# A change to a kernel

A Trainium2 kernel in raw Bass. Each change is traced through the code before it is run; then its result is given, and at the end why.

## The inputs

From the reference program:

~~~python
kernel_name = 'mk_early_fusion_d1_tok_img512_r4_22b54b'
~~~

The reference program's inputs, by name, type and shape:

~~~text
x: float32 [8, 3, 112, 112]
txt: float32 [8, 128, 128]
L0_tok_W_patch: float32 [768, 128]
L0_tok_b_patch: float32 [128]
L0_tok_pos_embed: float32 [1, 49, 128]
L0_tok_W_coord: float32 [128, 8]
L0_tok_b_coord: float32 [8]
L0_tok_W_spinor: float32 [128, 4]
L0_tok_b_spinor: float32 [4]
L0_tok_W_embed: float32 [8, 128]
L0_tok_b_embed: float32 [128]
L0_tok_ln_gamma: float32 [128]
L0_tok_ln_beta: float32 [128]
L0_tok_W_out: float32 [128, 128]
L0_tok_b_out: float32 [128]
L0_attn_W_qkv: float32 [128, 384]
L0_attn_b_qkv: float32 [384]
L0_attn_W_out: float32 [128, 128]
L0_attn_b_out: float32 [128]
L0_attn_decay_logits: float32 [8]
L0_attn_ln_g: float32 [128]
L0_attn_ln_b: float32 [128]
L0_ffn_attn_w: float32 [128, 1]
L0_ffn_attn_b: float32 [1]
L0_ffn_gate_w: float32 [128, 8]
L0_ffn_gate_b: float32 [8]
L0_ffn_w1: float32 [8, 128, 512]
L0_ffn_b1: float32 [8, 512]
L0_ffn_w2: float32 [8, 512, 128]
L0_ffn_b2: float32 [8, 128]
~~~

## The kernel

This version passes the check below. Parts that the changes do not touch are left out, as marked.

~~~python
from contextlib import ExitStack
import numpy as np
import concourse.bass as bass
from concourse import mybir
F32 = mybir.dt.float32
I32 = mybir.dt.int32
U32 = mybir.dt.uint32
ALU = mybir.AluOpType
ACT = mybir.ActivationFunctionType
AX_X = mybir.AxisListType.X
BATCH, CHANNELS, IMAGE, PATCH = 8, 3, 112, 16
GRID = IMAGE // PATCH
PATCHES = GRID * GRID
PATCH_DIM = CHANNELS * PATCH * PATCH
PATCH_CHUNKS = PATCH_DIM // 128
TEXT = 128
D = 128
COORDS, SPINOR = 8, 4
SPINOR_AT = 32
SEQ = PATCHES + TEXT
COLS = BATCH * SEQ
TOK_COLS = BATCH * PATCHES
TOK_HALF = TOK_COLS // 2
HEADS = 8
HEAD = D // HEADS
EXPERTS, HIDDEN, TOP = 8, 512, 2
HID_CHUNKS = HIDDEN // 128
EPS = 1e-5
PER = 2
GROUPS = BATCH // PER
GC = PER * SEQ
BANK = 512
LO = 128
HI = SEQ - LO
UNITS = BATCH * TOP
WARM_UPS = 10
LATE_GROUPS = (GROUPS - 2, GROUPS - 1)
TEXT_A, TEXT_B, IMG_A, IMG_B = range(4)
SET_COLS = (BATCH // 2 * TEXT, BATCH // 2 * TEXT, TOK_HALF, TOK_HALF)
SET_AT = [sum(SET_COLS[:n]) for n in range(5)]
MATS = [("center", D), ("ones_mean", D), ("coord_spinor", D), ("pos", PATCHES), ("embed", D), ("spinor_sum", D), ("tok_out", D), ("qkv", 3 * D), ("attn_out", D), ("gate", EXPERTS),
# ... lines 42 to 44 left out
VECS = ["b_patch", "b_coord_spinor", "b_embed", "tok_gamma", "tok_beta", "b_tok_out", "b_q", "b_k", "b_attn_out",
        "decay", "attn_gamma", "attn_beta", "pool_w", "pool_b"]
EARLY = 6
AT = {}
for _name, _n in MATS[:EARLY] + [(_v, 1) for _v in VECS] + MATS[EARLY:]:
    AT[_name] = (sum(n for _, n in AT.values()), _n)
PARAM_COLS = sum(n for _, n in AT.values())
EARLY_COLS = AT[MATS[EARLY][0]][0]
W1_AT, W2_AT, B1_AT, B2_AT = 0, HIDDEN, 2 * HIDDEN, 2 * HIDDEN + HID_CHUNKS
EXPERT_COLS = B2_AT + 1
def build(nc, patches, text, w_patch, params, experts, out):
    ctx = ExitStack()
    with ctx:
        def sb(name, shape, dt=F32):
            return ctx.enter_context(nc.sbuf_tensor(name, shape, dt))
        def sem(name):
            return ctx.enter_context(nc.semaphore(name))
# ... lines 62 to 117 left out
        expert_of = sb("expert_of", [1, UNITS], I32)
# ... lines 119 to 123 left out
        ps = ctx.enter_context(nc.psum_tensor("ps", [128, 8 * BANK], F32))
        def P(name):
            at, n = AT[name]
            return prm[:, at:at + n]
        def bank(k, n=GC, rows=slice(0, 128), at=0):
            return ps[rows, k * BANK + at:k * BANK + at + n]
        def hi_rows(n):
            return slice(64 * n, 64 * n + HI)
        def gcols(t, g):
            return t[:, g * GC:(g + 1) * GC]
        def bcols(t, b):
            return t[:, b * SEQ:(b + 1) * SEQ]
        def rcols(t, b):
            return t[:, bass.ds(b * SEQ, SEQ)]
        LO_A, LO_B, TAIL, HIGH, VALUE, AV, POST_X, POST_Y = range(8)
        OUT_BANKS = (VALUE, AV)
        GATE_AT = PER * SEQ
        SPREAD_AT = GATE_AT + EXPERTS
        def post_x(g):
            return VALUE if g == GROUPS - 1 else POST_X
        def post_y(g):
            return AV if g == GROUPS - 1 else POST_Y
        SET_BANKS = ((4, 5, 5, 4), (6, 7, 7, 6), (1, 0, 0, 1), (3, 2, 2, 3))
        def set_view(t, s):
            half = s % 2
            by_batch = t[:, :].rearrange("p (b l) -> p b l", b=BATCH)[:, half * BATCH // 2:(half + 1) * BATCH // 2, :]
            return by_batch[:, :, 0:PATCHES] if s >= IMG_A else by_batch[:, :, PATCHES:SEQ]
        def shaped(flat):
            return flat.rearrange("p (b l) -> p b l", b=BATCH // 2)
        def out_place(u, k):
            if isinstance(u, int) and u < 2:
                return bank(POST_Y, SEQ, at=u * SEQ)
            return bank(OUT_BANKS[k % 2], SEQ)
        def set_bank(s, which):
            return bank(SET_BANKS[s][which], SET_COLS[s])
        def dense(t, s):
            return t[:, SET_AT[s]:SET_AT[s + 1]]
        def set_decay(t, s):
            part = t[:, 0:PATCHES] if s >= IMG_A else t[:, PATCHES:SEQ]
            return part.unsqueeze(1).to_broadcast([128, BATCH // 2, part.shape[1]])
        def tok_bank(a, which):
            return bank(2 * a + which, TOK_HALF)
# ... lines 166 to 212 left out
        out_var_done = sem("out_var_done")
        out_log = sem("out_log")
        out_rstd_ready = sem("out_rstd_ready")
        h1_centered = sem("h1_centered")
# ... lines 217 to 261 left out
        gate_bcast_done = sem("gate_bcast_done")
        gates_ready = sem("gates_ready")
        w_fixed = sem("w_fixed")
        block = ctx.enter_context(nc.Block())
# ... lines 266 to 290 left out
            def decay(s, what):
                if what == "q":
                    pool.wait_ge(q_elu_ready[s], 1)
                    nc.gpsimd.tensor_tensor(set_view(q_dec, s), shaped(dense(q_pos, s)), set_decay(decay_q, s),
                                            ALU.mult).then_inc(q_dec_ready[s], 1)
                else:
                    pool.wait_ge(k_elu_ready[s], 1)
                    nc.gpsimd.tensor_tensor(set_view(k_dec, s), shaped(dense(k_pos, s)), set_decay(decay_k, s),
                                            ALU.mult).then_inc(k_dec_ready[s], 1)
            def multiply_sums(g):
                pool.wait_ge(q_dec_ready[TEXT_A + g // 2], 1)
                pool.wait_ge(q_dec_ready[IMG_A + g // 2], 1)
                pool.wait_ge(k_sum_ready, PER * (g + 1))
                nc.gpsimd.tensor_tensor(gcols(qk_sum, g), gcols(q_dec, g), gcols(k_sum, g),
                                        ALU.mult).then_inc(qk_sum_ready, 1)
# ... lines 306 to 319 left out
        def _(act):
# ... lines 321 to 326 left out
            def square_of_set(s):
                act.wait_ge(ln1_centered[s], 1)
                nc.scalar.activation(dense(sq1, s), set_bank(s, 0), ACT.Square).then_inc(ln1_squared[s], 1)
            def rstd_of_set(s):
                act.wait_ge(ln1_var_done[s], 1)
                nc.scalar.activation(dense(sq1, s), set_bank(s, 1), ACT.Ln, bias=eps_col[:, 0:1])\
                    .then_inc(ln1_log[s], 1)
                act.wait_ge(ln1_log[s], 1)
                nc.scalar.activation(dense(rstd1, s), dense(sq1, s), ACT.Exp, scale=-0.5)\
                    .then_inc(ln1_rstd_ready[s], 1)
            def q_parts(s):
                act.wait_ge(q_done[s], 1)
                nc.scalar.activation(dense(q_exp, s), set_bank(s, 2), ACT.Exp, bias=P("b_q"))\
                    .then_inc(q_parts_ready[s], 1)
                nc.scalar.activation(dense(q_pos, s), set_bank(s, 2), ACT.Relu, bias=P("b_q"))\
                    .then_inc(q_parts_ready[s], 1)
            def k_parts(s):
                act.wait_ge(k_done[s], 1)
                nc.scalar.activation(dense(k_exp, s), set_bank(s, 3), ACT.Exp, bias=P("b_k"))\
                    .then_inc(k_parts_ready[s], 1)
                if s in (TEXT_B, IMG_B):
                    nc.scalar.activation(dense(k_pos, s), set_bank(s, 3), ACT.Relu, bias=P("b_k"))\
                        .then_inc(k_parts_ready[s], 1)
            def decays():
                act.wait_ge(setup_vec, 7)
                nc.scalar.activation(lam[:, 4:5], lam[:, 3:4], ACT.Ln).then_inc(setup_act, 1)
                act.wait_ge(setup_act, 2)
                nc.scalar.mul(lam[:, 5:6], lam[:, 4:5], -1.0).then_inc(setup_act, 1)
                act.wait_ge(setup_act, 3)
                act.wait_ge(params_loaded, 16)
                nc.scalar.activation(decay_q[:], P("position"), ACT.Exp, scale=lam[:, 4:5]).then_inc(decay_ready, 1)
                nc.scalar.activation(decay_k[:], P("position"), ACT.Exp, scale=lam[:, 5:6]).then_inc(decay_ready, 1)
            def spinor_square(a):
                rows = slice(SPINOR_AT, SPINOR_AT + SPINOR)
                act.wait_ge(coords_done, a + 1)
                act.wait_ge(setup_vec, 4)
                nc.scalar.activation(coord_spin[rows, a, :], bank(2 * a + 1, TOK_HALF, rows), ACT.Square,
                                     bias=P("b_coord_spinor")[rows, :]).then_inc(spinor_ready, 1)
            def manifold_bias(a):
                act.wait_ge(manifold_done, a + 1)
                nc.scalar.activation(manifold[:, a, :], tok_bank(a, 0), ACT.Identity, bias=P("b_embed"))\
                    .then_inc(manifold_ready, 1)
            def tok_square(a):
                act.wait_ge(tok_centered, a + 1)
                nc.scalar.activation(tok_sq[:, a, :], tok_bank(a, 0), ACT.Square).then_inc(tok_squared, 1)
            def tok_rstds(a):
                act.wait_ge(tok_var_done, a + 1)
                nc.scalar.activation(tok_log[:, a, :], tok_bank(a, 1), ACT.Ln, bias=eps_col[:, 0:1])\
                    .then_inc(tok_log_ready, 1)
                act.wait_ge(tok_log_ready, a + 1)
                nc.scalar.activation(tok_rstd[:, a, :], tok_log[:, a, :], ACT.Exp, scale=-0.5)\
                    .then_inc(tok_rstd_ready, 1)
# ... lines 379 to 403 left out
            def den_reciprocal(g):
                act.wait_ge(den_done, g + 1)
                nc.scalar.activation(gcols(den_log, g), bank(POST_X + g % 2), ACT.Ln, bias=eps_col[:, 1:2])\
                    .then_inc(den_log_ready, 1)
                act.wait_ge(den_log_ready, g + 1)
                nc.scalar.activation(gcols(rden, g), gcols(den_log, g), ACT.Exp, scale=-1.0)\
                    .then_inc(rden_ready, 1)
            def copy_tail(b):
                act.wait_ge(tail_done, b + 1)
                if b >= 2:
                    act.wait_ge(av_done, b - 1)
                nc.scalar.activation(s_lo[b % 2][:, :, LO:SEQ],
                                     bank(TAIL, HEADS * HI).rearrange("p (a l) -> p a l", a=HEADS),
                                     ACT.Copy).then_inc(tail_copied, 1)
            def square_out(g):
                act.wait_ge(out_done, g + 1)
                nc.scalar.activation(sq2[:, g % 2, :], bank(post_x(g)), ACT.Square, bias=out_stat[:, 3:4])\
                    .then_inc(out_squared, 1)
            def rstd_out(g):
                act.wait_ge(out_var_done, g + 1)
                nc.scalar.activation(sq2[:, g % 2, :], bank(post_y(g)), ACT.Ln, bias=eps_col[:, 0:1])\
                    .then_inc(out_log, 1)
                act.wait_ge(out_log, g + 1)
                nc.scalar.activation(rstd2[:, g % 2, :], sq2[:, g % 2, :], ACT.Exp, scale=-0.5)\
                    .then_inc(out_rstd_ready, 1)
            def square_h1(g):
                act.wait_ge(h1_centered, g + 1)
                nc.scalar.activation(sq2[:, g % 2, :], bank(post_x(g)), ACT.Square).then_inc(h1_squared, 1)
            def rstd_h1(g):
                act.wait_ge(h1_var_done, g + 1)
                nc.scalar.activation(sq2[:, g % 2, :], bank(post_y(g)), ACT.Ln, bias=eps_col[:, 0:1])\
                    .then_inc(h1_log, 1)
                act.wait_ge(h1_log, g + 1)
                nc.scalar.activation(rstd2[:, g % 2, :], sq2[:, g % 2, :], ACT.Exp, scale=-0.5)\
                    .then_inc(h1_rstd_ready, 1)
            def exp_pool(g):
                act.wait_ge(score_bias_ready, g + 1)
                for b in (PER * g, PER * g + 1):
                    nc.scalar.activation(bcols(pool_exp, b), bank(post_x(g), SEQ, at=(b % PER) * SEQ), ACT.Exp,
                                         bias=score_bias[:, b:b + 1], accum_out=exp_sum[:, b:b + 1])\
                        .then_inc(pool_exp_ready, 1)
            def gelu_hidden(u, k):
                if not isinstance(u, int) or u >= 2:
                    act.wait_ge(down_done, u - 1)
                for c in range(HID_CHUNKS):
                    if c % 2 == 0:
                        act.wait_ge(up_done, u * 2 + (c // 2 + 1))
                    nc.scalar.activation(hid[k % 2][:, c, :], bank(2 * (k % 2) + c // 2, SEQ, at=(c % 2) * SEQ),
                                         ACT.Gelu, bias=w_fix[k][:, B1_AT + c:B1_AT + c + 1]).then_inc(hid_ready, 1)
            def exp_gate(g):
                act.wait_ge(gate_shift_ready, g + 1)
                nc.scalar.activation(gl[:, g, 2, :], gl[:, g, 0, :], ACT.Exp, bias=gl[:, g, 1, 0:1],
                                     accum_out=gl[:, g, 1, 1:2]).then_inc(gate_exp_ready, 1)
# ... lines 457 to 491 left out
            def gelu_out(u, k):
                act.wait_ge(down_done, u + 1)
                if not isinstance(u, int) or u >= 2:
                    act.wait_ge(acc_ready, u - 1)
                if isinstance(u, int) and u == 0:
                    act.wait_ge(gate_logits_ready, GROUPS)
                nc.scalar.activation(eo[k % 2], out_place(u, k), ACT.Gelu,
                                     bias=w_fix[k][:, B2_AT:B2_AT + 1]).then_inc(eo_ready, 1)
# ... lines 500 to 509 left out
        def _(dve):
# ... lines 511 to 524 left out
            def projection_weights():
                dve.wait_ge(params_loaded, 16)
                dve.reduce_sum(out_stat[:, 0:1], P("attn_out"), axis=AX_X).then_inc(w_out_step, 1)
                dve.tensor_scalar(pool_w128[:], ones[:, 0:128], P("pool_w"), None, ALU.mult).then_inc(w_out_step, 1)
                dve.wait_ge(w_out_step, 2)
                dve.tensor_scalar(out_stat[:, 1:2], out_stat[:, 0:1], 1.0 / D, None, ALU.mult)\
                    .then_inc(w_out_step, 1)
                dve.wait_ge(w_out_step, 3)
                dve.tensor_scalar(w_out_c[:], P("attn_out"), out_stat[:, 1:2], None, ALU.subtract)\
                    .then_inc(w_out_step, 1)
            def projection_bias():
                dve.wait_ge(v_done, 1)
                dve.tensor_tensor(out_stat[:, 3:4], P("b_attn_out"), bank(VALUE, 1, at=2 * D), ALU.subtract)\
                    .then_inc(w_out_step, 1)
            def decay_tables():
                dve.wait_ge(decay_ready, 2)
                dve.tensor_scalar(decay_q[:], decay_q[:], float(HEAD) ** -0.5, None, ALU.mult)\
                    .then_inc(decay_ready, 1)
                dve.wait_ge(decay_ready, 3)
                dve.tensor_tensor(decay_heads[:], decay_q[:, 0:PATCHES].unsqueeze(1).to_broadcast([128, HEADS, PATCHES]),
                                  P("head_mask").unsqueeze(2).to_broadcast([128, HEADS, PATCHES]), ALU.mult)\
                    .then_inc(decay_ready, 1)
            def add_positions(a):
                dve.wait_ge(early_params_loaded, 16)
                dve.wait_ge(embed_done, a + 1)
                dve.scalar_tensor_tensor(out=shaped(x_tok[:, a, :]), in0=shaped(tok_bank(a, 0)), scalar=P("b_patch"),
                                         in1=P("pos").unsqueeze(1).to_broadcast([128, BATCH // 2, PATCHES]),
                                         op0=ALU.add, op1=ALU.add).then_inc(x_ready, 1)
            def coordinates(a):
                dve.wait_ge(coords_done, a + 1)
                dve.tensor_scalar(coord_spin[0:COORDS, a, :], bank(2 * a + 1, TOK_HALF, slice(0, COORDS)),
                                  P("b_coord_spinor")[0:COORDS, :], None, ALU.add).then_inc(coords_ready, 1)
            def enhance(a):
                dve.wait_ge(manifold_ready, a + 1)
                dve.tensor_tensor(manifold[:, a, :], manifold[:, a, :], tok_bank(a, 1), ALU.mult)\
                    .then_inc(enh_mul, 1)
                dve.wait_ge(enh_mul, a + 1)
                dve.tensor_tensor(x_enh[:, a, :], manifold[:, a, :], x_tok[:, a, :], ALU.add)\
                    .then_inc(enh_ready, 1)
            def tok_normalize(a):
                dve.wait_ge(tok_rstd_ready, a + 1)
                dve.scalar_tensor_tensor(out=tok_n[:, a, :], in0=tok_bank(a, 0), scalar=P("tok_gamma"),
                                         in1=tok_rstd[:, a, :], op0=ALU.mult, op1=ALU.mult).then_inc(tok_mul, 1)
                dve.wait_ge(tok_mul, a + 1)
                dve.tensor_scalar(tok_n[:, a, :], tok_n[:, a, :], P("tok_beta"), None, ALU.add)\
                    .then_inc(tok_normed, 1)
            def tokens_out(a):
                dve.wait_ge(tok_out_done, a + 1)
                dve.tensor_scalar(set_view(h, IMG_A + a), shaped(tok_bank(a, 0)), P("b_tok_out"), None,
                                  ALU.add).then_inc(tok_in_h, 1)
            def normalize_set(s):
                dve.wait_ge(ln1_rstd_ready[s], 1)
                dve.tensor_tensor(set_view(xn, s), shaped(set_bank(s, 0)), shaped(dense(rstd1, s)),
                                  ALU.mult).then_inc(ln1_normed[s], 1)
            def elu_q(s):
                dve.wait_ge(q_parts_ready[s], 2)
                dve.scalar_tensor_tensor(out=dense(q_pos, s), in0=dense(q_exp, s), scalar=1.0, in1=dense(q_pos, s),
                                         op0=ALU.min, op1=ALU.add).then_inc(q_elu_ready[s], 1)
            def spread_heads(s, n):
                heads = slice(4 * n, 4 * n + 4)
                by_batch = q_heads[:, heads, :].rearrange("p h (b l) -> p h b l", b=BATCH)
                half = slice((s - IMG_A) * BATCH // 2, (s - IMG_A + 1) * BATCH // 2)
                dve.wait_ge(q_elu_ready[s], 1)
                for b in range(half.start, half.stop):
                    at = (b - half.start) * PATCHES
                    dve.tensor_tensor(by_batch[:, :, b, 0:PATCHES],
                                      dense(q_pos, s)[:, at:at + PATCHES].unsqueeze(1).to_broadcast([128, 4, PATCHES]),
                                      decay_heads[:, heads, :], ALU.mult).then_inc(q_heads_spread[s - IMG_A], 1)
            def elu_k(s):
                if s in (TEXT_B, IMG_B):
                    dve.wait_ge(k_parts_ready[s], 2)
                else:
                    dve.wait_ge(k_parts_ready[s], 1)
                    dve.tensor_scalar(dense(k_pos, s), set_bank(s, 3), P("b_k"), 0.0, ALU.add, ALU.max)\
                        .then_inc(k_pos_ready[s], 1)
                    dve.wait_ge(k_pos_ready[s], 1)
                dve.scalar_tensor_tensor(out=dense(k_pos, s), in0=dense(k_exp, s), scalar=1.0, in1=dense(k_pos, s),
                                         op0=ALU.min, op1=ALU.add).then_inc(k_elu_ready[s], 1)
            def decay_queries(s):
                dve.wait_ge(q_elu_ready[s], 1)
                dve.tensor_tensor(set_view(q_dec, s), shaped(dense(q_pos, s)), set_decay(decay_q, s),
                                  ALU.mult).then_inc(q_dec_ready[s], 1)
            def decay_keys(s):
                dve.wait_ge(k_elu_ready[s], 1)
                dve.tensor_tensor(set_view(k_dec, s), shaped(dense(k_pos, s)), set_decay(decay_k, s),
                                  ALU.mult).then_inc(k_dec_ready[s], 1)
            def running_sums(a):
                dve.wait_ge(k_dec_ready[TEXT_A + a], 1)
                dve.wait_ge(k_dec_ready[IMG_A + a], 1)
                for b in range(a * BATCH // 2, (a + 1) * BATCH // 2):
                    dve.tensor_tensor_scan(bcols(k_sum, b), ones[:], bcols(k_dec, b), 0.0,
                                           ALU.mult, ALU.add).then_inc(k_sum_ready, 1)
            def add_beta(a):
                half = slice(a * COLS // 2, (a + 1) * COLS // 2)
                dve.wait_ge(text_loaded[a], 16)
                dve.wait_ge(tok_in_h, a + 1)
                dve.tensor_scalar(h_beta[:, half], h[:, half], P("attn_beta"), None, ALU.add)\
                    .then_inc(h_beta_ready, 1)
            add_positions(0)
            coordinates(0)
            enhance(0)
            add_positions(1)
            normalize_set(TEXT_A)
            coordinates(1)
            tok_normalize(0)
            enhance(1)
            tokens_out(0)
            decay_tables()
            elu_q(TEXT_A)
            decay_queries(TEXT_A)
            tok_normalize(1)
            normalize_set(IMG_A)
            elu_k(TEXT_A)
            tokens_out(1)
            elu_q(IMG_A)
            elu_k(IMG_A)
            spread_heads(IMG_A, 0)
            normalize_set(TEXT_B)
            normalize_set(IMG_B)
            spread_heads(IMG_A, 1)
            projection_weights()
            running_sums(0)
            def add_value_bias(b):
                dve.wait_ge(v_done, b + 1)
                if b >= 2:
                    dve.wait_ge(av_done, b - 1)
                for rows, at, dst, first in ((slice(0, 128), 0, v_lo[b % 2], 0), (hi_rows(0), D, v_hi[b % 2], 0),
                                             (hi_rows(1), D, v_hi[b % 2], D // 2)):
                    n = dst.shape[1] * HEAD
                    halves = dst[rows, :, :].rearrange("p (j r) (a c) -> p j (r a) c", r=2, a=2)[:, :, 0:4:3, :]
                    dve.tensor_tensor(halves, bank(VALUE, n, rows, at).rearrange("p (j r c) -> p j r c", r=2, c=HEAD),
                                      P("bias_v")[rows, first:first + n].rearrange("p (j r c) -> p j r c", r=2, c=HEAD),
                                      ALU.add).then_inc(v_ready, 1)
            def mask_lo(b, n):
                dve.wait_ge(lo_done, 2 * b + n + 1)
                dve.tensor_tensor(s_lo[b % 2][:, 4 * n:4 * n + 4, 0:LO],
                                  bank(LO_A + n, 4 * LO).rearrange("p (a l) -> p a l", a=4),
                                  P("causal").unsqueeze(1).to_broadcast([128, 4, LO]),
                                  ALU.mult).then_inc(lo_masked, 1)
            def mask_high(b):
                dve.wait_ge(high_done, b + 1)
                for n in range(2):
                    rows = hi_rows(n)
                    dve.tensor_tensor(s_hi[b % 2][rows], bank(HIGH, 4 * HI, rows).rearrange("p (a l) -> p a l", a=4),
                                      P("causal_hi")[rows].unsqueeze(1).to_broadcast([HI, 4, HI]),
                                      ALU.mult).then_inc(high_masked, 1)
            def divide(b):
                dve.wait_ge(rden_ready, b // PER + 1)
                dve.wait_ge(av_done, b + 1)
                dve.tensor_tensor(bcols(att, b), bank(AV, SEQ), bcols(rden, b), ALU.mult).then_inc(att_ready, 1)
            def residual(g):
                dve.wait_ge(out_rstd_ready, g + 1)
                if g >= 2:
                    dve.wait_ge(h1_ready, g - 1)
                dve.scalar_tensor_tensor(out=attn_x[:, g % 2, :], in0=bank(post_x(g)), scalar=out_stat[:, 3:4],
                                         in1=rstd2[:, g % 2, :], op0=ALU.add, op1=ALU.mult).then_inc(out_mul, 1)
                dve.wait_ge(h_beta_ready, g // 2 + 1)
                dve.wait_ge(out_mul, g + 1)
                dve.scalar_tensor_tensor(out=gcols(h1, g), in0=attn_x[:, g % 2, :], scalar=P("attn_gamma"),
                                         in1=gcols(h_beta, g), op0=ALU.mult, op1=ALU.add).then_inc(h1_ready, 1)
            def normalize_h1(g):
                dve.wait_ge(h1_rstd_ready, g + 1)
                dve.tensor_tensor(gcols(xn3, g), bank(post_x(g)), rstd2[:, g % 2, :], ALU.mult).then_inc(h1_normed, 1)
            def score_shifts(g):
                two = slice(PER * g, PER * g + PER)
                dve.wait_ge(score_done, g + 1)
                dve.tensor_reduce(score_neg_max[:, two], bank(post_x(g)).rearrange("p (b l) -> p b l", b=PER),
                                  axis=AX_X, op=ALU.max, negate=True).then_inc(score_max_ready, 1)
                dve.wait_ge(score_max_ready, g + 1)
                dve.tensor_scalar(score_bias[:, two], score_neg_max[:, two], P("pool_b"), P("pool_b"), ALU.subtract,
                                  ALU.add).then_inc(score_bias_ready, 1)
            def pool_group(g):
                two = slice(PER * g, PER * g + PER)
                for b in (PER * g, PER * g + 1):
                    dve.wait_ge(pool_exp_ready, b + 1)
                    dve.scalar_tensor_tensor(out=bcols(pool_prod, b), in0=bcols(xn3, b), scalar=1.0,
                                             in1=bcols(pool_exp, b), op0=ALU.mult, op1=ALU.mult,
                                             accum_out=pooled_raw[:, b:b + 1]).then_inc(pooled_step, 1)
                dve.reciprocal(exp_rsum[:, two], exp_sum[:, two]).then_inc(pooled_step, 1)
                dve.wait_ge(pooled_step, 3 * (g + 1))
                dve.tensor_tensor(pooled[:, two], pooled_raw[:, two], exp_rsum[:, two], ALU.mult)\
                    .then_inc(pooled_ready, 1)
            def gate_logits(g):
                dve.wait_ge(gate_done, g + 1)
                dve.tensor_tensor(gl[:, g, 0, :], bank(POST_Y, EXPERTS, slice(0, PER), at=GATE_AT), P("bias_gate")[0:PER, :],
                                  ALU.add).then_inc(gate_logits_ready, 1)
                dve.wait_ge(gate_logits_ready, g + 1)
                dve.tensor_reduce(gl[:, g, 1, 0:1], gl[:, g, 0, :], axis=AX_X, op=ALU.max, negate=True)\
                    .then_inc(gate_shift_ready, 1)
            def gate_top(*groups):
                for g in groups:
                    dve.wait_ge(gate_exp_ready, g + 1)
                    if g in LATE_GROUPS:
                        dve.wait_ge(gates_summed, g - LATE_GROUPS[0] + 1)
                    dve.reciprocal(gl[:, g, 1, 2:3], gl[:, g, 1, 1:2]).then_inc(gate_step[g], 1)
                for g in groups:
                    dve.wait_ge(gate_step[g], 1)
                    dve.tensor_scalar(gl[:, g, 3, :], gl[:, g, 2, :], gl[:, g, 1, 2:3], None, ALU.mult)\
                        .then_inc(gate_step[g], 1)
                for g in groups:
                    dve.wait_ge(gate_step[g], 2)
                    dve.max(gl[:, g, 4, :], gl[:, g, 3, :]).then_inc(gate_step[g], 1)
                for g in groups:
                    dve.wait_ge(gate_step[g], 3)
                    dve.max_index(gate_idx[:, g, :], gl[:, g, 4, :], gl[:, g, 3, :]).then_inc(gate_step[g], 1)
                    dve.scalar_tensor_tensor(out=gl[:, g, 1, 3:4], in0=gl[:, g, 4, 0:1], scalar=1e-9,
                                             in1=gl[:, g, 4, 1:2], op0=ALU.add, op1=ALU.add)\
                        .then_inc(gate_step[g], 1)
                for g in groups:
                    dve.wait_ge(gate_step[g], 5)
                    dve.tensor_copy(gate_cat[:, g, 1, :], gate_idx[:, g, 0:TOP]).then_inc(gate_step[g], 1)
                    dve.reciprocal(gl[:, g, 1, 4:5], gl[:, g, 1, 3:4]).then_inc(gate_step[g], 1)
                for g in groups:
                    dve.wait_ge(gate_step[g], 7)
                    dve.tensor_scalar(gate_cat[:, g, 0, :], gl[:, g, 4, 0:TOP], gl[:, g, 1, 4:5], None, ALU.mult)\
                        .then_inc(gate_step[g], 1)
                for g in groups:
                    dve.wait_ge(gate_step[g], 8)
                    for kind in range(2):
                        dve.tensor_tensor(gate_rows[:, g, kind, :].rearrange("p (b s) -> p b s", s=TOP),
                                          P("diag")[0:PER, 0:PER * TOP].rearrange("p (b s) -> p b s", s=TOP),
                                          gate_cat[:, g, kind, :].unsqueeze(1).to_broadcast([PER, PER, TOP]),
                                          ALU.mult).then_inc(gate_rows_ready, 1)
            def shift_gates(g):
                dve.wait_ge(gate_shift_ready, g + 1)
                dve.tensor_scalar(gl[:, g, 4, :], gl[:, g, 0, :], gl[:, g, 1, 0:1], None, ALU.add)\
                    .then_inc(gates_shifted, 1)
            def sum_gates(g):
                dve.wait_ge(gate_exp_ready, g + 1)
                dve.reduce_sum(gl[:, g, 1, 1:2], gl[:, g, 2, :], axis=AX_X).then_inc(gates_summed, 1)
            def keep_gates(g):
                n = PER * TOP
                dve.wait_ge(gate_bcast_done, g + 1)
                src = POST_X if g == GROUPS - 1 else POST_Y
                dve.tensor_copy(gate_all[:, g * n:(g + 1) * n], bank(src, n, at=SPREAD_AT)).then_inc(gates_ready, 1)
                dve.tensor_copy(expert_of[:, g * n:(g + 1) * n], bank(src, n, slice(0, 1), at=SPREAD_AT + n))\
                    .then_inc(gates_ready, 1)
            dve.wait_ge(v_zeroed, 5)
            for b in range(BATCH):
                g = b // 2
                if b == 0:
                    projection_bias()
                add_value_bias(b)
                if b % 2 == 0:
                    mask_lo(b, 0)
                    if g >= 2:
                        normalize_h1(g - 2)
                    mask_lo(b, 1)
                    mask_high(b)
                    if g >= 2:
                        score_shifts(g - 2)
                    if b >= 1:
                        divide(b - 1)
                    if g >= 3:
                        gate_top(g - 3)
                else:
                    if g >= 2:
                        pool_group(g - 2)
                    mask_lo(b, 0)
                    mask_lo(b, 1)
                    if g >= 1 and b < BATCH - 1:
                        residual(g - 1)
                    mask_high(b)
                    if g >= 2:
                        gate_logits(g - 2)
                    if g >= 3:
                        keep_gates(g - 3)
                    divide(b - 1)
                    if b == BATCH - 1:
                        residual(g - 1)
                if b == 0:
                    elu_q(TEXT_B)
                    elu_k(TEXT_B)
                    elu_q(IMG_B)
                    elu_k(IMG_B)
                elif b == 1:
                    decay_keys(IMG_B)
                    running_sums(1)
                elif b == 2:
                    spread_heads(IMG_B, 0)
                    add_beta(0)
                elif b == 3:
                    spread_heads(IMG_B, 1)
                elif b == 4:
                    add_beta(1)
            last = GROUPS - 1
            def fetch(u, k):
                if not isinstance(u, int) or u >= 4:
                    dve.wait_ge(eo_ready, u - 3)
                e = dve.value_load(expert_of[0:1, bass.ds(u, 1)], min_val=0, max_val=EXPERTS - 1)
                dve.tensor_copy(w_fix[k], expert_w[:, bass.ds(e, 1), :].rearrange("p a n -> p (a n)"))\
                    .then_inc(w_fixed, 1)
            def combine(b, u):
                dve.wait_ge(eo_ready, u + 1)
                dve.scalar_tensor_tensor(out=acc, in0=eo[0], scalar=gate_all[:, bass.ds(u, 1)],
                                         in1=rcols(h1, b), op0=ALU.mult, op1=ALU.add).then_inc(acc_ready, 1)
            def combine_last(b, u):
                dve.wait_ge(acc_ready, u)
                dve.wait_ge(eo_ready, u + 1)
                dve.scalar_tensor_tensor(out=rcols(out_sb, b), in0=eo[1], scalar=gate_all[:, bass.ds(u, 1)],
                                         in1=acc, op0=ALU.mult, op1=ALU.add).then_inc(acc_ready, 1)
                dve.wait_ge(acc_ready, u + 1)
            dve.wait_ge(experts_loaded, 16)
            dve.wait_ge(high_done, BATCH)
            divide(BATCH - 1)
            fetch(0, 0)
            normalize_h1(last - 1)
            fetch(1, 1)
            residual(last)
            fetch(2, 2)
            gate_top(last - 2)
            score_shifts(last - 1)
            fetch(3, 3)
            normalize_h1(last)
            keep_gates(last - 2)
            score_shifts(last)
            pool_group(last - 1)
            pool_group(last)
            gate_logits(last - 1)
            shift_gates(last - 1)
            gate_logits(last)
            shift_gates(last)
            fetch(4, 0)
            combine(0, 0)
            fetch(5, 1)
            combine_last(0, 1)
            combine(1, 2)
            fetch(6, 2)
            sum_gates(last - 1)
            sum_gates(last)
            gate_top(last - 1, last)
            combine_last(1, 3)
            fetch(7, 3)
            keep_gates(last - 1)
            keep_gates(last)
            dve.wait_ge(gates_ready, 2 * GROUPS)
            with dve.Fori(1, UNITS // 4 - 1) as i:
                for n in range(2):
                    u = i * 4 + 2 * n
                    combine(i * 2 + n, u)
                    fetch(u + 4, 2 * n)
                    combine_last(i * 2 + n, u + 1)
                    fetch(u + 5, 2 * n + 1)
            for n in range(2):
                combine(BATCH - 2 + n, UNITS - 4 + 2 * n)
                combine_last(BATCH - 2 + n, UNITS - 3 + 2 * n)
        @block.tensor
        def _(pe):
            def mm(*args, **kw):
                return nc.tensor.matmul(*args, **kw)
            qkv = P("qkv")
            center = P("center")
            mean = P("ones_mean")
            def keep_warm(products, at):
                for _ in range(products):
                    mm(bank(at, SEQ), ones[:, 0:128], ones[:], start=True, stop=True)
            def embed(a, first, end):
                pe.wait_ge(patches_loaded[a], 16)
                for c in range(first, end):
                    last = mm(tok_bank(a, 0), patch_w[:, c, :], patch_in[:, a, c, :], start=(c == 0),
                              stop=(c == PATCH_CHUNKS - 1))
                if end == PATCH_CHUNKS:
                    last.then_inc(embed_done, 1)
            def coordinates(a):
                pe.wait_ge(x_ready, a + 1)
                mm(tok_bank(a, 1), P("coord_spinor"), x_tok[:, a, :], start=True, stop=True)\
                    .then_inc(coords_done, 1)
            def manifolds(a):
                pe.wait_ge(coords_ready, a + 1)
                pe.wait_ge(spinor_ready, a + 1)
                mm(tok_bank(a, 0), P("embed"), coord_spin[:, a, :], start=True, stop=True)
                mm(tok_bank(a, 1), P("spinor_sum"), coord_spin[:, a, :], start=True, stop=True)\
                    .then_inc(manifold_done, 1)
            def tok_center(a):
                pe.wait_ge(enh_ready, a + 1)
                mm(tok_bank(a, 0), center, x_enh[:, a, :], start=True, stop=True).then_inc(tok_centered, 1)
            def tok_variance(a):
                pe.wait_ge(tok_squared, a + 1)
                mm(tok_bank(a, 1), mean, tok_sq[:, a, :], start=True, stop=True).then_inc(tok_var_done, 1)
            def tok_project(a):
                pe.wait_ge(tok_normed, a + 1)
                mm(tok_bank(a, 0), P("tok_out"), tok_n[:, a, :], start=True, stop=True).then_inc(tok_out_done, 1)
            def center_set(s):
                if s >= IMG_A:
                    pe.wait_ge(tok_in_h, s - IMG_A + 1)
                else:
                    pe.wait_ge(text_loaded[s], 16)
                mm(set_bank(s, 0), center, set_view(h, s), start=True, stop=True).then_inc(ln1_centered[s], 1)
            def variance_set(s):
                pe.wait_ge(ln1_squared[s], 1)
                mm(set_bank(s, 1), mean, dense(sq1, s), start=True, stop=True).then_inc(ln1_var_done[s], 1)
            def project_q(s):
                pe.wait_ge(ln1_normed[s], 1)
                mm(set_bank(s, 2), qkv[:, 0:D], set_view(xn, s), start=True, stop=True).then_inc(q_done[s], 1)
            def project_k(s):
                pe.wait_ge(ln1_normed[s], 1)
                mm(set_bank(s, 3), qkv[:, D:2 * D], set_view(xn, s), start=True, stop=True).then_inc(k_done[s], 1)
            pe.wait_ge(setup_vec, 3)
            keep_warm(WARM_UPS, POST_Y)
            pe.wait_ge(patch_w_loaded, 16)
            embed(0, 0, PATCH_CHUNKS)
            pe.wait_ge(early_params_loaded, 16)
            center_set(TEXT_A)
            coordinates(0)
            embed(1, 0, PATCH_CHUNKS // 2)
            manifolds(0)
            variance_set(TEXT_A)
            embed(1, PATCH_CHUNKS // 2, PATCH_CHUNKS)
            tok_center(0)
            coordinates(1)
            tok_variance(0)
            manifolds(1)
            pe.wait_ge(params_loaded, 16)
            project_q(TEXT_A)
            tok_project(0)
            project_k(TEXT_A)
            tok_center(1)
            center_set(IMG_A)
            tok_variance(1)
            variance_set(IMG_A)
            center_set(TEXT_B)
            tok_project(1)
            project_q(IMG_A)
            project_k(IMG_A)
            variance_set(TEXT_B)
            center_set(IMG_B)
            variance_set(IMG_B)
            def denominators(g):
                pe.wait_ge(qk_sum_ready, g + 1)
                if g >= 2:
                    pe.wait_ge(den_log_ready, g - 1)
                elif g == 0:
                    pe.wait_ge(k_parts_ready[TEXT_B], 2)
                mm(bank(POST_X + g % 2), P("block_ones"), gcols(qk_sum, g), start=True, stop=True)\
                    .then_inc(den_done, 1)
            def values(b):
                if b == 0:
                    pe.wait_ge(k_pos_ready[TEXT_A], 1)
                else:
                    pe.wait_ge(v_ready, 3 * b)
                if b == 1:
                    pe.wait_ge(w_out_step, 5)
                at = b * SEQ
                mm(bank(VALUE, D), xn[:, at:at + LO], qkv[:, 2 * D:3 * D], start=True, stop=True)
                if b == 0:
                    mm(bank(VALUE, 1, at=2 * D), mean, P("b_attn_out"), start=True, stop=True)
                for n in range(2):
                    last = mm(bank(VALUE, D // 2, hi_rows(n), at=D), xn[:, at + LO:at + SEQ],
                              qkv[:, 2 * D + n * D // 2:2 * D + (n + 1) * D // 2], start=True, stop=True)
                last.then_inc(v_done, 1)
            def scores_lo(b, n):
                at = b * SEQ
                if b % 4 == 0:
                    pe.wait_ge(q_heads_loaded[b // 4 * 2 + n], 16 * HEADS // 2)
                pe.wait_ge(q_heads_spread[b // 4], 4 * n + 4)
                pe.wait_ge(k_dec_ready[TEXT_A + b // 4], 1)
                pe.wait_ge(k_dec_ready[IMG_A + b // 4], 1)
                if b >= 1:
                    pe.wait_ge(lo_masked, 2 * b - 1 + n)
                mm(bank(LO_A + n, 4 * LO), k_dec[:, at:at + LO], q_heads[:, 4 * n:4 * n + 4, at:at + LO],
                   start=True, stop=True).then_inc(lo_done, 1)
            def scores_tail(b):
                at = b * SEQ
                if b == 0:
                    pe.wait_ge(q_parts_ready[IMG_B], 2)
                else:
                    pe.wait_ge(tail_copied, b)
                mm(bank(TAIL, HEADS * HI), k_dec[:, at:at + LO], q_heads[:, :, at + LO:at + SEQ],
                   start=True, stop=True).then_inc(tail_done, 1)
            def scores_high(b):
                at = b * SEQ
                if b == 0:
                    pe.wait_ge(k_parts_ready[IMG_B], 2)
                else:
                    pe.wait_ge(high_masked, 2 * b)
                for n in range(2):
                    last = mm(bank(HIGH, 4 * HI, hi_rows(n)), k_dec[:, at + LO:at + SEQ],
                              q_heads[:, 4 * n:4 * n + 4, at + LO:at + SEQ], start=True, stop=True)
                last.then_inc(high_done, 1)
            def attend(b):
                pe.wait_ge(v_ready, 3 * b + 3)
                pe.wait_ge(lo_masked, 2 * b + 2)
                pe.wait_ge(tail_copied, b + 1)
                pe.wait_ge(high_masked, 2 * b + 2)
                if b >= 1:
                    pe.wait_ge(att_ready, b)
                p = b % 2
                for r in range(2):
                    for j in range(HEADS // 2):
                        mm(bank(AV, SEQ, slice(32 * j, 32 * j + 32)), v_lo[p][:, 2 * j + r, :],
                           s_lo[p][:, 2 * j + r, :], start=(r == 0), stop=False)
                    for j in range(HEADS // 2):
                        rows, at_head = hi_rows(j // 2), 2 * (j % 2) + r
                        last = mm(bank(AV, HI, slice(32 * j, 32 * j + 32), at=LO), v_hi[p][rows, at_head, :],
                                  s_hi[p][rows, at_head, :], start=False, stop=(r == 1))
                last.then_inc(av_done, 1)
            def project_out(g):
                pe.wait_ge(att_ready, PER * (g + 1))
                if g == 0:
                    pe.wait_ge(den_log_ready, 3)
                elif g < GROUPS - 1:
                    pe.wait_ge(pool_exp_ready, PER * g)
                mm(bank(post_x(g)), w_out_c[:], gcols(att, g), start=True, stop=True).then_inc(out_done, 1)
            def variance_out(g):
                pe.wait_ge(out_squared, g + 1)
                if g == 0:
                    pe.wait_ge(den_log_ready, 4)
                mm(bank(post_y(g)), mean, sq2[:, g % 2, :], start=True, stop=True).then_inc(out_var_done, 1)
            def center_h1(g):
                pe.wait_ge(h1_ready, g + 1)
                mm(bank(post_x(g)), center, gcols(h1, g), start=True, stop=True).then_inc(h1_centered, 1)
            def variance_h1(g):
                pe.wait_ge(h1_squared, g + 1)
                if 1 <= g < GROUPS - 1:
                    pe.wait_ge(gate_logits_ready, g)
                if g == GROUPS - 2:
                    pe.wait_ge(gates_ready, 2)
                mm(bank(post_y(g)), mean, sq2[:, g % 2, :], start=True, stop=True).then_inc(h1_var_done, 1)
            def pool_scores(g):
                pe.wait_ge(h1_normed, g + 1)
                mm(bank(post_x(g)), pool_w128[:], gcols(xn3, g), start=True, stop=True).then_inc(score_done, 1)
            def gates(g):
                pe.wait_ge(pooled_ready, g + 1)
                if g < GROUPS - 2:
                    pe.wait_ge(out_log, g + 2)
                elif g == GROUPS - 2:
                    pe.wait_ge(gates_ready, 2 * g)
                else:
                    pe.wait_ge(gate_logits_ready, g)
                mm(bank(POST_Y, EXPERTS, slice(0, PER), at=GATE_AT), pooled[:, PER * g:PER * g + PER], P("gate"),
                   start=True, stop=True).then_inc(gate_done, 1)
            def spread_gates(g):
                pe.wait_ge(gate_rows_ready, 2 * (g + 1))
                if g == GROUPS - 3:
                    pe.wait_ge(h1_log, g + 2)
                elif g == GROUPS - 2:
                    pe.wait_ge(gate_logits_ready, GROUPS)
                    pe.wait_ge(eo_ready, 2)
                elif g == GROUPS - 1:
                    pe.wait_ge(pool_exp_ready, BATCH - PER)
                mm(bank(POST_X if g == GROUPS - 1 else POST_Y, 2 * PER * TOP, at=SPREAD_AT), ones[0:PER, 0:128],
                   gate_rows[:, g, :, :].rearrange("p k n -> p (k n)"), start=True, stop=True).then_inc(gate_bcast_done, 1)
            last = GROUPS - 1
            for b in range(BATCH):
                g = b // 2
                values(b)
                if b % 2 == 0 and g >= 2:
                    center_h1(g - 2)
                scores_lo(b, 0)
                if b % 2 == 1 and g >= 1:
                    project_out(g - 1)
                if b % 2 == 0 and g >= 2:
                    variance_h1(g - 2)
                if b == 0:
                    project_q(TEXT_B)
                    project_q(IMG_B)
                    project_k(IMG_B)
                    project_k(TEXT_B)
                scores_lo(b, 1)
                if b % 2 == 1 and g >= 1:
                    variance_out(g - 1)
                scores_tail(b)
                scores_high(b)
                if b % 2 == 0 and g >= 2:
                    pool_scores(g - 2)
                if b == BATCH - 1:
                    pe.wait_ge(out_log, last)
                    spread_gates(last - 3)
                if b % 2 == 1 and g >= 2:
                    gates(g - 2)
                if b < 2:
                    denominators(b)
                elif b == 2:
                    denominators(2)
                    denominators(3)
                if b >= 1:
                    attend(b - 1)
            def up(u, k, b):
                pe.wait_ge(w_fixed, u + 1)
                if not isinstance(u, int) or u >= 2:
                    pe.wait_ge(hid_ready, u * 4 - 4)
                for c in range(HID_CHUNKS):
                    last = mm(bank(2 * (k % 2) + c // 2, SEQ, at=(c % 2) * SEQ),
                              w_fix[k][:, W1_AT + 128 * c:W1_AT + 128 * (c + 1)], rcols(xn3, b), start=True, stop=True)
                    if c % 2:
                        last.then_inc(up_done, 1)
            def down(u, k):
                pe.wait_ge(hid_ready, u * 4 + 4)
                if not isinstance(u, int) or u >= 4:
                    pe.wait_ge(eo_ready, u - 1)
                for c in range(HID_CHUNKS):
                    last = mm(out_place(u, k), w_fix[k][:, W2_AT + 128 * c:W2_AT + 128 * (c + 1)],
                              hid[k % 2][:, c, :], start=(c == 0), stop=(c == HID_CHUNKS - 1))
                last.then_inc(down_done, 1)
            attend(BATCH - 1)
            center_h1(last - 1)
            project_out(last)
            variance_h1(last - 1)
            variance_out(last)
            up(0, 0, 0)
            pool_scores(last - 1)
            up(1, 1, 0)
            center_h1(last)
            pe.wait_ge(h1_log, last)
            pe.wait_ge(gates_ready, 2 * (last - 2))
            down(0, 0)
            variance_h1(last)
            down(1, 1)
            spread_gates(last - 2)
            pool_scores(last)
            up(2, 2, 1)
            up(3, 3, 1)
            gates(last - 1)
            pe.wait_ge(pool_exp_ready, BATCH - PER)
            keep_warm(3, POST_X)
            gates(last)
            pe.wait_ge(pool_exp_ready, BATCH)
            pe.wait_ge(h1_log, GROUPS)
            keep_warm(4, POST_X)
            down(2, 2)
            for k in range(4):
                up(4 + k, k, 2 + k // TOP)
                down(3 + k, (k + 3) % 4)
                if k == 1:
                    spread_gates(last - 1)
                    spread_gates(last)
            with pe.Fori(2, UNITS // 4) as i:
                for k in range(4):
                    up(i * 4 + k, k, i * 2 + k // 2)
                    down(i * 4 + (k - 1), (k + 3) % 4)
            down(UNITS - 1, 3)
def _param_array(t):
    prm = np.zeros((128, PARAM_COLS), np.float32)
    def put(name, a, row=0):
        at, n = AT[name]
        a = np.asarray(a, np.float32)
        a = a[:, None] if a.ndim == 1 else a
        prm[row:row + a.shape[0], at:at + a.shape[1]] = a
    at, _ = AT["coord_spinor"]
    put("coord_spinor", t["L0_tok_W_coord"])
    prm[:, at + SPINOR_AT:at + SPINOR_AT + SPINOR] = t["L0_tok_W_spinor"]
    put("embed", t["L0_tok_W_embed"])
    put("tok_out", t["L0_tok_W_out"])
    put("qkv", t["L0_attn_W_qkv"])
    put("attn_out", t["L0_attn_W_out"])
    put("gate", t["L0_ffn_gate_w"])
    put("bias_v", np.broadcast_to(t["L0_attn_b_qkv"][2 * D:], (128, D)))
    put("bias_gate", np.broadcast_to(t["L0_ffn_gate_b"], (128, EXPERTS)))
    put("pos", t["L0_tok_pos_embed"][0].T)
    put("ones_mean", np.full((128, D), 1.0 / D))
    put("center", np.eye(D) - 1.0 / D)
    put("spinor_sum", np.ones((SPINOR, D)), SPINOR_AT)
    head_of = np.arange(D) // HEAD
    put("block_ones", head_of[:, None] == head_of[None, :])
    put("causal", np.arange(LO)[None, :] >= np.arange(128)[:, None])
    for n in range(2):
        put("causal_hi", np.arange(HI)[None, :] >= np.arange(HI)[:, None], 64 * n)
    put("position", np.broadcast_to(np.arange(SEQ), (128, SEQ)))
    put("head_mask", head_of[:, None] == np.arange(HEADS)[None, :])
    put("diag", np.repeat(np.eye(BATCH), TOP, axis=1))
    put("b_patch", t["L0_tok_b_patch"])
    put("b_coord_spinor", t["L0_tok_b_coord"])
    put("b_coord_spinor", t["L0_tok_b_spinor"], SPINOR_AT)
    put("b_embed", t["L0_tok_b_embed"])
    put("tok_gamma", t["L0_tok_ln_gamma"])
    put("tok_beta", t["L0_tok_ln_beta"])
    put("b_tok_out", t["L0_tok_b_out"])
    put("b_q", t["L0_attn_b_qkv"][:D])
    put("b_k", t["L0_attn_b_qkv"][D:2 * D])
    put("b_attn_out", t["L0_attn_b_out"])
    put("decay", np.repeat(t["L0_attn_decay_logits"], HEAD))
    put("attn_gamma", t["L0_attn_ln_g"])
    put("attn_beta", t["L0_attn_ln_b"])
    put("pool_w", t["L0_ffn_attn_w"])
    put("pool_b", np.broadcast_to(t["L0_ffn_attn_b"], (128,)))
    return prm
def kernel(**inputs):
    import concourse.bacc as _bacc
    from concourse.bass_utils import run_bass_kernel_spmd as _run
    t = {k: np.asarray(v) for k, v in inputs.items()}
    patches = t["x"].reshape(BATCH, CHANNELS, GRID, PATCH, GRID, PATCH).transpose(1, 3, 5, 0, 2, 4)
    arrays = {
        "patches": patches.reshape(PATCH_CHUNKS, 128, 2, TOK_HALF).transpose(1, 2, 0, 3),
        "text": t["txt"].transpose(2, 0, 1),
        "w_patch": t["L0_tok_W_patch"].reshape(PATCH_CHUNKS, 128, D).transpose(1, 0, 2),
        "params": _param_array(t),
        "experts": np.concatenate([
            t["L0_ffn_w1"].transpose(1, 0, 2),
            t["L0_ffn_w2"].reshape(EXPERTS, HID_CHUNKS, 128, D).transpose(2, 0, 1, 3).reshape(128, EXPERTS, HIDDEN),
            t["L0_ffn_b1"].reshape(EXPERTS, HID_CHUNKS, 128).transpose(2, 0, 1),
            t["L0_ffn_b2"].T[:, :, None]], axis=2),
    }
    nc = _bacc.Bacc("TRN2", target_bir_lowering=False, num_devices=1)
    arrays = {k: np.ascontiguousarray(a) for k, a in arrays.items()}
    args = [nc.dram_tensor(k, a.shape, mybir.dt.from_np(a.dtype), kind="ExternalInput").ap()
            for k, a in arrays.items()]
    out = nc.dram_tensor("out", (D, COLS), F32, kind="ExternalOutput").ap()
    build(nc, *args, out)
    r = _run(nc, [arrays], core_ids=[0])
    return np.ascontiguousarray(r.results[0]["out"].reshape(D, BATCH, SEQ).transpose(1, 2, 0))
~~~

## The check

Each version is built for the chip and then run in the instruction-level simulator with its race detector on. The run must end, and the outputs must be finite and agree with the reference within bounds. A version can fail by a data race, a semaphore race, a deadlock, NaN or inf, wrong values, a read of memory that it has not written, or a refusal by the build. The simulator fills memory that was never written with NaN and refuses most reads of bytes that still belong to an earlier tile.

## Change 1, to the kernel above

~~~diff
--- before.py
+++ after.py
@@ -785,13 +785,13 @@
                     if g >= 1 and b < BATCH - 1:
                         residual(g - 1)
                     mask_high(b)
-                    if g >= 2:
+                    if b < BATCH - 1 and g >= 2:
                         gate_logits(g - 2)
-                    if g >= 3:
-                        keep_gates(g - 3)
                     divide(b - 1)
                     if b == BATCH - 1:
                         residual(g - 1)
+                        gate_logits(g - 2)
+                        keep_gates(g - 3)
                 if b == 0:
                     elu_q(TEXT_B)
                     elu_k(TEXT_B)
@@ -827,6 +827,7 @@
             dve.wait_ge(experts_loaded, 16)
             dve.wait_ge(high_done, BATCH)
             divide(BATCH - 1)
+            dve.wait_ge(gates_ready, 2)
             fetch(0, 0)
             normalize_h1(last - 1)
             fetch(1, 1)
@@ -1087,10 +1088,7 @@
                 scores_high(b)
                 if b % 2 == 0 and g >= 2:
                     pool_scores(g - 2)
-                if b == BATCH - 1:
-                    pe.wait_ge(out_log, last)
-                    spread_gates(last - 3)
-                if b % 2 == 1 and g >= 2:
+                if b % 2 == 1 and 2 <= g < last:
                     gates(g - 2)
                 if b < 2:
                     denominators(b)
@@ -1099,6 +1097,9 @@
                     denominators(3)
                 if b >= 1:
                     attend(b - 1)
+            pe.wait_ge(out_log, last)
+            spread_gates(last - 3)
+            gates(last - 2)
             def up(u, k, b):
                 pe.wait_ge(w_fixed, u + 1)
                 if not isinstance(u, int) or u >= 2:
~~~

### Trace

1. Hunks in order, with GROUPS = 4, last = 3, BATCH = 8, SEQ = 177, GC = 354.
 - DVE loop: at b=7, `gate_logits(1)` and `keep_gates(0)` move behind `divide(6)` and `residual(2)`. This touches POST_Y, gl, gate_all, expert_of, gate_logits_ready, gate_shift_ready, gates_ready.
 - DVE tail: `dve.wait_ge(gates_ready, 2)` is added before `fetch(0, 0)`.
 - PE loop: the out_log wait and `spread_gates(0)` leave b=7, and `gates(g - 2)` is limited to g < 3.
 - PE after the loop: the out_log wait, `spread_gates(last - 3)` and `gates(last - 2)` now follow `attend(6)`. They write POST_Y columns 362 to 369 and 354 to 361.

2. Trip counts. DVE b=5: g=2 and b<7, so `gate_logits(0)` still runs before `divide(4)`. PE b=5: 2 <= 2 < 3, so `gates(0)` still runs before `attend(4)`. DVE b=7: the first condition is false; the block under `b == BATCH - 1` calls `gate_logits(3-2=1)` and `keep_gates(3-3=0)`. Formerly keep_gates ran for g>=3 on odd b, which is only b=7, so nothing is lost. PE after the loop: `spread_gates(0)`, `gates(1)`. Each call happens once, and the counts on gate_done, gate_bcast_done, gate_logits_ready and gates_ready are unchanged.

3. Does the new order make a cycle between PE and DVE? New PE order from b=7: scores_high(7), attend(6), wait out_log 3, spread_gates(0), gates(1), attend(7), center_h1(2), project_out(3), variance_h1(2). New DVE order: pool_group(1), masks of b=7, divide(6), residual(2), gate_logits(1), keep_gates(0), divide(7).
 - attend(6) needs v_ready 21, lo_masked 14, tail_copied 7, high_masked 14 and att_ready 6. The last comes from divide(5) in DVE b=6. tail_copied 7 was already demanded by `scores_tail(7)` ahead of it.
 - divide(6) needs `av_done` 7, from attend(6), which no longer has anything of the gate chain in front of it.
 - residual(2) needs out_rstd_ready 3, h1_ready 1, h_beta_ready 2. project_out(2) and variance_out(2) precede on PE and wait on att_ready 6, pool_exp_ready 4 and out_squared 3.
 - spread_gates(0) needs gate_rows_ready 2, from `gate_top(0)` in DVE b=6. gates(1) needs pooled_ready 2, from pool_group(1), which opens DVE b=7.
 - gate_logits(1) needs gate_done 2, and keep_gates(0) needs gate_bcast_done 1; PE reaches both after attend(6) without waiting for divide(6) or residual(2).
 - attend(7) needs att_ready 7, from divide(6); center_h1(2) needs h1_ready 3, from residual(2); variance_h1(2) needs gate_logits_ready 2 and gates_ready 2. All of these are earlier on DVE than divide(7), which waits for av_done 8. No cycle between the two.

4. ACT's call order is left out (lines 457 to 491). Could `exp_gate(1)` sit in front of something that DVE now needs before gate_logits(1)? The newly earlier needs are rden_ready 4 and out_rstd_ready 3.
 - rden_ready 4: `variance_out(0)` waits `den_log_ready, 4` at b=3, long before, and the Exp follows the Ln inside `den_reciprocal`, so ACT has passed it.
 - out_rstd_ready 3: in the passing code gates(1) waited for out_log 3, so exp_gate(1) had to come after rstd_out(2)'s Ln; the Exp follows in the same function.
 - tail_copied 7 comes from copy_tail(6), shown above to precede the gate chain already. If exp_gate(1) stands before copy_tail(7), it now waits longer, yet attend(6), divide(6), residual(2) and gates(1) do not need copy_tail(7). The deadlock suspicion closes for any ACT order that the passing version permits.

5. POST_Y as a shared bank. ACT reads it in rstd_out(2)'s Ln; `pe.wait_ge(out_log, last)` asks for 3 and stays in front of spread_gates(0), so that read is complete. Can keep_gates(0) read POST_Y while gates(1) writes it? The Trainium skill's PSUM page makes a TensorE write and a VectorE read of one bank and quadrant a collision whatever the columns. In the new block gate_logits(1) is first, with `dve.wait_ge(gate_done, g + 1)` = 2, which is gates(1)'s own increment. keep_gates(0) follows it in the DVE stream, so both matmuls have ended before either read.

6. The next PE writer of POST_Y. attend(7) writes AV, center_h1(2) POST_X, project_out(3) VALUE, since post_x(3) is VALUE. variance_h1(2) is first back on POST_Y and waits `gate_logits_ready, g` = 2 and `gates_ready, 2`; these cover the two DVE reads even in their later place. rstd_h1(2) on ACT can read only after that matmul. `down(0, 0)` stands later still, behind gates_ready 2 and h1_log 3. No bank conflict.

7. POST_X, AV and VALUE. residual(2) reads POST_X; center_h1(2) overwrites it after h1_ready 3. attend(6) starts earlier relative to the gate chain: its AV bank was read by divide(5), covered by `pe.wait_ge(att_ready, b)` = 6. attend(7) overwrites AV after att_ready 7. project_out(3) overwrites VALUE; add_value_bias(7)'s reads ended by v_ready 24, which attend(7) waits for. variance_out(3) overwrites AV only behind project_out(3), which needs att_ready 8.

8. Accumulation bits. The start=True of spread_gates(0) and gates(1) clears bits of the POST_Y bank. Each of these two groups is one matmul, `down(0, 0)`, which accumulates in POST_Y, stands later, and AV, where attend accumulates, is another bank. Values are not disturbed.

9. expert_of before `fetch(0, 0)`. keep_gates(0) writes columns 0 to 3 with `dve.tensor_copy(expert_of[...])...then_inc(gates_ready, 1)`. It is now nearer to `dve.value_load(expert_of[0:1, bass.ds(u, 1)]...)`. Formerly residual(2)'s `dve.wait_ge(out_mul, g + 1)` stood between them. Is the new read ordered? The Vector engine page says that AWS's compiler treats a same-engine read-after-write as needing a semaphore; the added `dve.wait_ge(gates_ready, 2)` is exactly that. Only keep_gates increments gates_ready, twice per group, and only group 0 has been issued, so 2 means both copies are done. fetch(1) to fetch(3) read columns 1 to 3 of the same write, and fetch(4) comes after keep_gates(1) as before.

10. Other neighbours in DVE order. residual(2) writes attn_x slot 0 after h1_ready 1, and h1 group 2; neither is touched by the gate calls. gate_logits(1) writes gl group 1 and waits gate_logits_ready 2 before its reduction. gate_top(1) later waits gate_exp_ready 2. w_fix and eo storage is in omitted lines, but fetch(0,0) still follows divide(7) with av_done 8, so it is no earlier in relation to any PE reader than before.

11. Weighing. No deadlock, lost call, bank overlap or unordered read appears. The riskiest new access is fetch(0,0)'s load of expert_of, closed by the added wait for gates_ready 2; next is keep_gates(0)'s read of POST_Y behind gates(1), closed by gate_logits(1)'s gate_done wait. The forecast is that the version passes, with the unseen ACT order as the remaining doubt.

Verdict before the run: it passes the check (chance of passing: 93 in 100).

### Result

The version passed the check.

## Why change 1 passed

A near version failed with a data race:

~~~text
RaceCondition: Single-core race (core 0)
READ(expert_of) without proper synchronization with prior op WRITE(expert_of) which is DVE instruction #174, but this READ is only synchronized with DVE instructions through #171.
Prior Instruction I-756 : DVE TensorCopy out=[dt.int32@expert_of_set:[[16, 1], [1, 4]]] in=[dt.float32@ps_set+3950:[[4096, 1], [1, 4]]]  update:S[gates_ready]++1
Current Instruction I-763 : DVE TensorLoad out=[R[DVE_tmp_load_expert_of_762]] in=[dt.int32@expert_of_set:[[16, 1], [1, 1]]] 
~~~

From that version to this one:

~~~diff
--- before.py
+++ after.py
@@ -828,4 +828,5 @@
             dve.wait_ge(high_done, BATCH)
             divide(BATCH - 1)
+            dve.wait_ge(gates_ready, 2)
             fetch(0, 0)
             normalize_h1(last - 1)
~~~

The change brings `keep_gates(0)` close to `fetch(0, 0)`. Its second copy writes `expert_of[:, 0:4]`, and `fetch(0, 0)` loads `expert_of[0:1, bass.ds(u, 1)]` into a register on the same engine. Only two waits, on experts_loaded and high_done, and `divide(7)` lie between; the waits of `divide(7)` are on rden_ready and av_done, and none of the four says that the copy has ended.

In the passing kernel `residual(2)` followed `keep_gates(0)`; its `dve.wait_ge(out_mul, g + 1)` waits for a later DVE instruction. Here `residual(2)` comes first. The added `dve.wait_ge(gates_ready, 2)` restores the order: only `keep_gates` increments that semaphore, twice per group, and only group 0 has been issued, so 2 means both copies are done.

The near version differs by that line alone. Its message names TensorCopy I-756, `update:S[gates_ready]++1`, as DVE instruction #174, and TensorLoad I-763 as synchronized only through #171. The deciding rule comes from the message, and the Vector engine page points the same way: it says that AWS's compiler treats a same-engine read-after-write as needing a semaphore.

The moved POST_Y accesses stay ordered by `gate_done` 2 before the reads, and by `gate_logits_ready` 2 and `gates_ready` 2 before `variance_h1(2)` writes.

On a chip. No chip run of this version is shown, and a pass in the simulator leaves that open.

The trace in hindsight. The forecast was right. Step 9 decided it: it found the `expert_of` read, named `out_mul` as the protection that had moved away, and closed the read with the wait for 2; the near version's message confirms that. Step 5 rightly used `gate_done` 2 to keep `keep_gates(0)` off POST_Y while `gates(1)` writes.

Step 3 is false in one detail: `pool_group(1)` does not open DVE b=7, since `add_value_bias(7)` stands before it. The conclusion is unaffected, because the waits of `add_value_bias(7)`, v_done 8 and av_done 6, are met by PE work ahead of `spread_gates(0)` and `gates(1)`. The att_ready 8 of step 7 recounts correctly as PER * (3 + 1).

Step 4 had to argue without ACT's call order, which is left out; the pass settles that doubt for deadlock in the simulator.

To carry over. When work is reordered on the Vector engine, list which semaphore waits used to stand between each SBUF write and a later register load of it on that engine, and check that one still covers the write.
